# A change to a kernel

A Trainium2 kernel in raw Bass. Each change is traced through the code before it is run; then its result is given, and at the end why.

## The inputs

From the reference program:

~~~python
kernel_name = 'mk_decoder_postln_d1_seqx_r8_d5aff5'
~~~

The reference program's inputs, by name, type and shape:

~~~text
x: float32 [64, 64, 256]
ctx_2048: float32 [64, 64, 256]
mask_1xSxS2_ff0: float32 [1, 64, 64]
L0_attn_qkv: float32 [256, 768]
L0_attn_o_proj: float32 [256, 256]
L0_attn_gamma: float32 [256]
L0_attn_beta: float32 [256]
L0_xattn_Wq: float32 [256, 2048]
L0_xattn_bq: float32 [2048]
L0_xattn_Wk: float32 [256, 512]
L0_xattn_bk: float32 [512]
L0_xattn_Wv: float32 [256, 512]
L0_xattn_bv: float32 [512]
L0_xattn_Wo: float32 [2048, 256]
L0_xattn_qn_w: float32 [128]
L0_xattn_kn_w: float32 [128]
L0_ffn_gate_w: float32 [64, 256]
L0_ffn_gu_w: float32 [64, 128, 256]
L0_ffn_dp_w: float32 [64, 256, 64]
L0_ffn_sh_gate_w: float32 [64, 256]
L0_ffn_sh_up_w: float32 [64, 256]
L0_ffn_sh_down_w: float32 [256, 64]
L0_ffn_sh_gate1_w: float32 [1, 256]
~~~

## The kernel

This version passes the check below. Parts that the changes do not touch are left out, as marked.

~~~python
from collections import namedtuple
from contextlib import ExitStack
import concourse.bass as bass
from concourse import mybir
F32 = mybir.dt.float32
F32R = mybir.dt.float32r
BF16 = mybir.dt.bfloat16
I32 = mybir.dt.int32
U32 = mybir.dt.uint32
ALU = mybir.AluOpType
ACT = mybir.ActivationFunctionType
AX = mybir.AxisListType
P = 128
B, S, D = 64, 64, 256
C = D // P
N = B * S
TILES = N // P
HEADS, KV, HD = 16, 4, 128
PAIRS = HEADS // 2
QW, KW = HEADS * HD, KV * HD
EXPERTS, INNER, TOP_K = 64, 64, 8
EPAIRS = EXPERTS // 2 + 1
GROUP = 3
GROUPS = EPAIRS // GROUP
XW = 272
# ... lines 26 to 28 left out
NEAR = REGION - (N - MIDDLE * P)
FAR_ROW = 1 + EXPERTS * REGION
FAR_CHUNK, FAR_FROM, FAR_STEPS = 6, 4, 16
# ... lines 32 to 38 stand in the diff
GU_W = EPAIRS * 512 + 256
DP_W = 2 * EPAIRS * D
SHARED_FIRST = 2
# ... lines 42 to 46 left out
HI, LO = 0, 1
PASSES = ((HI, HI), (LO, HI), (HI, LO))
def decoder(nc, x, ctx, mask, qkv, o_proj, gamma, beta, wq, bq, wk, bk, wv, bv, wo, qn_w, kn_w, router, gate_up,
            down, out):
    x1_d = nc.dram_tensor("x1_scratch", [N, D], F32).ap()
    slot_d = nc.dram_tensor("slot_scratch", [SLOT_ROWS, XW], F32).ap()
# ... lines 53 to 58 stand in the diff
    kept = ExitStack()
    count = kept.enter_context(nc.sbuf_tensor("count", [P, EXPERTS], F32))
    jump = kept.enter_context(nc.sbuf_tensor("jump", [P, EXPERTS], F32))
    w8 = kept.enter_context(nc.sbuf_tensor("w8", [P, TILES, TOP_K], F32))
    weights = {name: kept.enter_context(nc.semaphore(name)) for name in ("gu_in", "dp_in", "tables_in")}
    scattered = [kept.enter_context(nc.semaphore(f"scattered{n}")) for n in range(2)]
    xrow = [kept.enter_context(nc.sbuf_tensor(f"xrow{n}", [P, XW], F32)) for n in range(2)]
    with ExitStack() as place:
        dp = place.enter_context(nc.sbuf_tensor("dp", [P, DP_W], F32))
        gu = place.enter_context(nc.sbuf_tensor("gu", [P, GU_W], F32))
# ... lines 69 to 72 left out
    attention_phase(nc, attention, x, ctx, mask, qkv, o_proj, gamma, beta, wq, bq, wk, bk, wv, bv, wo, qn_w, kn_w,
                    router, x1_d, slot_d, row_d, meta_d, place_d, first_d, bound_d, count, jump, gate_up, down, gu, dp,
                    places, rows, slot_of, weights, scattered, xrow)
    nc.clear_and_free_semaphores(list(attention.values()))
# ... lines 77 to 83 stand in the diff
def wait_alone(eng, signal, count, held):
    eng.wait_ge(signal, count)
# ... lines 86 to 106 left out
def attention_phase(nc, sig, x, ctx, mask, qkv, o_proj, gamma, beta, wq, bq, wk, bk, wv, bv, wo, qn_w, kn_w, router,
                    x1_d, slot_d, row_d, meta_d, place_d, first_d, bound_d, count, jump, gate_up, down, gu, dp,
                    places, rows, slot_of, weights, scattered, xrow):
    with ExitStack() as stack:
        def sb(name, shape, dt=F32):
            return stack.enter_context(nc.sbuf_tensor(name, shape, dt))
        wq_w = [sb(f"wq_w{n}", [P, C, QW], F32R) for n in (HI, LO)]
        wkv_w = [sb(f"wkv_w{n}", [P, C, 2 * KW], F32R) for n in (HI, LO)]
# ... lines 115 to 120 left out
        q_work = sb("q_work", [P, 2 * QW])
        bkv_b = sb("bkv_b", [P, 2 * KW])
# ... lines 123 to 131 left out
        x1t = [sb(f"x1t{n}", [P, C, P], F32R) for n in (HI, LO)]
        ctx_in = sb("ctx_in", [P, C, P])
        ctxt = [sb(f"ctxt{n}", [P, C, P], F32R) for n in (HI, LO)]
        k2 = sb("k2", [P, KV, HD])
        v2_new = sb("v2_new", [P, KW])
# ... lines 137 to 139 left out
        with nc.sbuf_tensor("wo_stage", [P, HEADS * D], F32) as wo_stage:
            pass
        o2t = [sb(f"o2t{n}", [P, HEADS, P], F32R) for n in (HI, LO)]
        with nc.sbuf_tensor("turned_home", [P, 3 * C * D], F32) as turned_home:
            pass
        wo_w = [sb(f"wo_w{n}", [P, HEADS, D], F32R) for n in (HI, LO)]
        router_w = sb("router_w", [P, C, EXPERTS + 1])
# ... lines 147 to 149 left out
        identity = sb("identity", [P, P])
# ... lines 151 to 190 left out
        x2t = sb("x2t", [P, C, P])
        logits = sb("logits", [P, EXPERTS + 1])
        top = sb("top", [P, TOP_K])
        rest = sb("rest", [P, EXPERTS])
        chosen = sb("chosen", [P, EXPERTS], BF16)
        ranks = sb("ranks", [P, EXPERTS])
        before = sb("before", [P, P], BF16)
        ones = sb("ones", [P, P], BF16)
# ... lines 199 to 215 left out
        sh_p = sb("sh_p", [P, 1])
        def bank(name, n):
# ... lines 218 to 223 stand in the diff
            if tile is not None:
                stage(tile.n, *which)
# ... lines 226 to 228 left out
        def flat(a):
            return a.rearrange("p a b -> p (a b)")
# ... lines 231 to 259 left out
        def _(sp):
# ... lines 261 to 276 left out
            def store_row(tile):
                t, slot, uses = tile
# ... lines 279 to 379 left out
        def _(pool):
# ... lines 381 to 430 left out
            def power_h1(t):
# ... lines 432 to 449 left out
            def scale_keys(t):
                pool.wait_ge(sig["k_rstd"], t + 1)
                nc.gpsimd.tensor_tensor(k2s[:, :, :], k2[:, :, :], k2_rs[:, :].unsqueeze(2).to_broadcast([P, KV, HD]),
                                        ALU.mult).then_inc(sig["k_normed"], 1)
            def bias_values(t):
                if isinstance(t, int) and t == 0:
                    pool.wait_ge(sig["small_loaded"], 16 * SMALL)
                pool.wait_ge(sig["v2_copied"], t + 1)
# ... lines 458 to 460 left out
            def scatter(tile, k):
                t, slot, uses = tile
# ... lines 463 to 467 left out
                nc.gpsimd.indirect_dma_start(
                    out=slot_d[:, :],
                    out_offset=bass.IndirectOffsetOnAxis(ap=xrow[slot][:, SLOT8 + k:SLOT8 + k + 1].bitcast(U32), axis=0),
                    in_=xrow[slot][:, :], in_offset=None, bounds_check=SLOT_ROWS - 1, oob_is_err=False)\
                    .then_inc(scattered[slot], 16)
# ... lines 473 to 481 stand in the diff
                    at_slot(f, scatter, k)
                at(e, power_h2)
                for k in range(6, TOP_K):
# ... lines 485 to 491 left out
        def _(pe):
            def transpose_in(target, source):
                for c in range(C):
                    last = nc.tensor.transpose(target[:, c * P:(c + 1) * P], source[:, c * P:(c + 1) * P],
                                               identity[:, :])
                return last
            def product(target, left, right):
                for n, (a, b) in enumerate(PASSES):
                    for c in range(C):
                        last = nc.tensor.matmul(target, left[a][:, c, :], right(b, c), start=(n == 0 and c == 0),
                                                stop=(n == len(PASSES) - 1 and c == C - 1))
                return last
            def x_transpose(t):
# ... lines 505 to 512 left out
            def self_transpose(t):
                pe.wait_ge(sig["qk_copied"], t + 1)
                for c in range(C):
                    last = nc.tensor.transpose(bank_a[:, 0, c * P:(c + 1) * P], qk[:, c * P:(c + 1) * P],
                                               identity[:, :])
                last.then_inc(sig["qk_transposed"], 1)
            def self_score(t):
                pe.wait_ge(sig["qkt_copied"], t + 1)
                for c in range(C):
                    last = nc.tensor.matmul(bank_a[:, 1, 0:P], tt[:, c, :], xnf[:, c, :], start=(c == 0),
                                            stop=(c == C - 1))
                last.then_inc(sig["self_scored"], 1)
            def self_probs_transpose(t):
                pe.wait_ge(sig["self_exp"], t + 1)
                pe.wait_ge(sig["x1_lo"], t)
                nc.tensor.transpose(bank_b[:, 0, 0:P], p1[:, :], identity[:, :]).then_inc(sig["self_pt"], 1)
            def self_attend(t):
                pe.wait_ge(sig["self_pt_copied"], t + 1)
                nc.tensor.matmul(bank_b[:, 0, 0:D], p1t[:, :], v, start=True, stop=True).then_inc(sig["self_proj"], 1)
            def x1_transpose(t):
                pe.wait_ge(sig["x1_normed"], t + 1)
                transpose_in(bank_b[:, 0, :], x1).then_inc(sig["x1_transposed"], 1)
            def query_project(t, g):
                if isinstance(t, int) and t == 0 and g == 0:
                    pe.wait_ge(sig["wq_lo"], 1)
                if g == 0:
# ... lines 539 to 572 stand in the diff
            def cross_score(t):
                pe.wait_ge(sig["kt_copied"], t + 1)
                pe.wait_ge(sig["qt_copied"], 2 * t + 2)
                for n in range(2):
                    for p in range(PAIRS):
                        last = nc.tensor.matmul(bank_c[:, n, p * S:(p + 1) * S],
                                                q2t[:, n, 2 * p:2 * p + 2, :].rearrange("p h s -> p (h s)"),
                                                k2t[:, p // 2, n * S:(n + 1) * S], start=True, stop=True)
                    last.then_inc(sig["scored"], 1)
            def cross_probs_transpose(t):
                pe.wait_ge(sig["cross_probs"], t + 1)
                pe.wait_ge(sig["h2_done"], t)
                for p in range(PAIRS):
                    last = nc.tensor.transpose(bank_d[:, p // 4, (p % 4) * P:(p % 4 + 1) * P],
                                               s2[:, p, :, :].rearrange("p a b -> p (a b)"), identity[:, :])
                last.then_inc(sig["cross_pt"], 1)
            def cross_attend(t, m):
# ... lines 590 to 594 left out
                for g in range(2 * m, 2 * m + 2):
                    for n in range(2):
                        last = nc.tensor.matmul(bank_d[:, n, (g % 2) * 256:(g % 2 + 1) * 256],
                                                v2[n * S:(n + 1) * S, g, :], p2t[n * S:(n + 1) * S, 2 * g:2 * g + 2, :],
                                                start=True, stop=True)
                last.then_inc(sig["cross_out"], 1)
            def cross_output(t):
# ... lines 602 to 604 left out
                for n, (a, b) in enumerate(PASSES):
                    for h in range(HEADS):
                        last = nc.tensor.matmul(bank_d[:, 0, 0:D], o2t[a][:, h, :], wo_w[b][:, h, :],
                                                start=(n == 0 and h == 0),
                                                stop=(n == len(PASSES) - 1 and h == HEADS - 1))
                last.then_inc(sig["cross_proj"], 1)
            def x2_transpose(tile):
# ... lines 612 to 631 stand in the diff
                at(d, query_transpose, 0)
                at_slot(f, x2_transpose)
                at(b, self_project)
# ... lines 635 to 648 stand in the diff
                at(c, query_project, 3)
                at(b, self_probs_transpose)
                at(d, cross_probs_transpose)
                at(c, key_project)
                at(c, value_project)
                at(d, cross_attend, 0)
            def fuse():
                pe.wait_ge(sig["qkv_loaded"], 16)
                for n, target in enumerate((bank_c[:, 0, :], bank_c[:, 1, :], bank_d[:, 0, :])):
                    for k in range(C):
                        for c in range(C):
                            last = nc.tensor.transpose(target[:, k * D + c * P:k * D + (c + 1) * P],
                                                       qkv_parts[:, c, n * D + k * P:n * D + (k + 1) * P], identity[:, :])
                    last.then_inc(sig["fused_turned"], 1)
                pe.wait_ge(sig["fused_copied"], 3)
                pe.wait_ge(sig["o_loaded"], 16)
                for c in range(C):
# ... lines 666 to 668 left out
                    for k in range(C):
                        last = nc.tensor.matmul(bank_d[:, c, D:2 * D], turned[2][:, k, c * P:(c + 1) * P], o_w[:, k, :],
# ... lines 671 to 676 left out
        def _(act):
            def copy(done, target, source, start, count):
                act.wait_ge(sig[start], count)
                nc.scalar.activation(target, source, ACT.Copy).then_inc(sig[done], 1)
# ... lines 681 to 690 left out
            def square_keys(t):
# ... lines 692 to 694 left out
                for g in range(KV):
                    last = nc.scalar.activation(k2s[:, g, :], k2[:, g, :], ACT.Square, accum_out=k2_ss[:, g:g + 1])
                last.then_inc(sig["k_squared"], 1)
            def x_high(t):
# ... lines 699 to 706 left out
            def copy_self_probs(t):
                copy("self_pt_copied", p1t[:, :], bank_b[:, 0, 0:P], "self_pt", t + 1)
            def x1_high(t):
                copy("x1_hi", flat(x1t[HI][:, :, :]), bank_b[:, 0, 0:D], "x1_transposed", t + 1)
            def ctx_high(t):
                act.wait_ge(sig["v2_projected"], t)
# ... lines 713 to 726 stand in the diff
                act.wait_ge(sig["k_transposed"], t + 1)
                nc.scalar.activation(flat(k2t[:, :, :]), bank_e[:, 0, :], ACT.Copy, scale=key_scale[:, :])\
                    .then_inc(sig["kt_copied"], 1)
            def copy_queries(t, n):
                copy("qt_copied", q2t[:, :, n * half:(n + 1) * half, :].rearrange("p b h s -> p h b s"),
# ... lines 732 to 742 left out
            def route_exp(t):
# ... lines 744 to 746 left out
                nc.scalar.activation(sh_e[:, :], logits[:, EXPERTS:EXPERTS + 1], ACT.Exp, scale=-1.0)\
                    .then_inc(sig["shared_exp"], 1)
            def step(a, b, c, d, e, f):
                at(b, copy_qk)
# ... lines 751 to 762 stand in the diff
                at(c, square_queries, 2)
                at(c, square_queries, 3)
# ... lines 765 to 778 left out
            act.dma_start(router_w[:, :, :], split3(router)).then_inc(sig["small_loaded"], 16)
# ... lines 780 to 786 left out
        def _(dve):
# ... lines 788 to 803 left out
            def x_norm(t):
# ... lines 805 to 807 left out
            def x_low(t):
# ... lines 809 to 833 left out
            def x1_low(t):
                low("x1_lo", flat(x1t[LO][:, :, :]), bank_b[:, 0, 0:D], flat(x1t[HI][:, :, :]), "x1_hi", t + 1)
            def ctx_low(t):
# ... lines 837 to 843 stand in the diff
                dve.wait_ge(sig[name + "_sumsq"], n1)
                nc.vector.tensor_scalar(ve, ss, 1.0 / HD, RMS_EPS, ALU.mult, ALU.add)\
                    .then_inc(sig[name + "_var"], 1)
            def key_square(t):
                dve.wait_ge(sig["k_squared"], t + 1)
                nc.vector.tensor_scalar(k2_ve[:, :], k2_ss[:, :], 1.0 / HD, RMS_EPS, ALU.mult, ALU.add)\
                    .then_inc(sig["k_var"], 1)
                if isinstance(t, int) and t == 0:
# ... lines 852 to 858 stand in the diff
                dve.wait_ge(sig["q_squared"], 4 * t + 2 * n + 2)
# ... lines 860 to 883 left out
            def cross_normalise(t):
# ... lines 885 to 887 left out
            def cross_out_low(t, m):
# ... lines 889 to 892 left out
            def x2_add(t):
                dve.wait_ge(sig["cross_proj"], t + 1)
                dve.wait_ge(sig["x1_res_loaded"], 16 * t + 16)
                nc.vector.tensor_tensor(h2[:, :], x1_res[:, :], bank_d[:, 0, 0:D], ALU.add).then_inc(sig["h2_done"], 1)
                dve.wait_ge(sig["h2_done"], t + 1)
                moments(h2, h2_stat, h2_mv, h2_ve, "h2", t + 1)
            def x2_norm(tile):
                t, slot, uses = tile
                if isinstance(t, int) and t < 2:
                    dve.wait_ge(sig["rows_numbered"], 2)
                else:
                    dve.wait_ge(scattered[slot], 16 * TOP_K * uses)
                    dve.wait_ge(sig[f"row_stored{slot}"], 16 * uses)
                normalise("x2_normed", xrow[slot][:, 0:D], h2, h2_mv, h2_rs, "h2", t + 1)
                token = xrow[slot][:, TOK:TOK + 1]
                nc.vector.tensor_scalar_add(token, token, float(2 * COLS * P)).then_inc(sig["token_named"], 1)
# ... lines 909 to 915 stand in the diff
                nc.vector.tensor_scalar_mul(top_neg[:, :], top[:, 0:1], -1.0).then_inc(sig["top_bias"], 1)
                nc.vector.match_replace(rest[:, :], top[:, :], logits[:, 0:EXPERTS], REMOVED)\
                    .then_inc(sig["top_removed"], 1)
                dve.wait_ge(sig["top_removed"], n1)
                nc.vector.tensor_tensor(chosen[:, :], rest[:, :], logits[:, 0:EXPERTS], ALU.not_equal)\
                    .then_inc(sig["top_mask"], 1)
            def route_weigh(tile):
                t, slot, uses = tile
# ... lines 924 to 926 left out
                nc.vector.tensor_tensor(rkept[:, :], rexp[:, :], chosen[:, :], ALU.mult).then_inc(sig["route_kept"], 1)
# ... lines 928 to 930 left out
                nc.vector.tensor_reduce(rsum[:, :], rkept[:, :], AX.X, ALU.add).then_inc(sig["route_sum"], 1)
                dve.wait_ge(sig["shared_plus"], n1)
                nc.vector.reciprocal(xrow[slot][:, GATE:GATE + 1], sh_p[:, :]).then_inc(sig["shared_gate"], 1)
# ... lines 934 to 939 left out
            def mid_way():
# ... lines 941 to 953 left out
                for k in range(6):
                    dve.wait_ge(sig["mid_step"], 5 + k)
                    old, new, d = scan[k % 2], scan[1 - k % 2], 1 << k
                    nc.vector.tensor_tensor(new[:, EXPERTS:], old[:, EXPERTS:], old[:, EXPERTS - d:2 * EXPERTS - d],
                                            ALU.add).then_inc(sig["mid_step"], 1)
# ... lines 959 to 965 left out
                nc.vector.tensor_tensor(jump[:, :], extra[:, :], ends[:, :], ALU.subtract).then_inc(sig["mid_step"], 1)
                dve.wait_ge(sig["mid_step"], 14)
            def place(tile):
                t, slot, uses = tile
                n1 = t + 1
                if isinstance(t, int) and t == 0:
                    dve.wait_ge(sig["tables_made"], TABLES)
# ... lines 973 to 981 stand in the diff
                    n2 = t + (1 - MIDDLE)
                    nc.vector.tensor_tensor(beyond[:, :], ranks[:, :], ends[:, :], ALU.is_ge)                        .then_inc(sig["beyond_found"], 1)
                    dve.wait_ge(sig["beyond_found"], n2)
                    nc.vector.tensor_tensor(extra[:, :], beyond[:, :], jump[:, :], ALU.mult)                        .then_inc(sig["beyond_moved"], 1)
                    dve.wait_ge(sig["beyond_moved"], n2)
                    nc.vector.tensor_tensor(ranks[:, :], ranks[:, :], extra[:, :], ALU.add).then_inc(sig["moved"], 1)
# ... lines 988 to 1061 left out
            def table_rows():
# ... lines 1063 to 1072 left out
                nc.vector.tensor_tensor(moved, far, jumped, ALU.mult).then_inc(sig["depth"], 1)
                nc.vector.tensor_tensor(skipped, far, depth, ALU.mult).then_inc(sig["depth"], 1)
            def table_starts():
                dve.wait_ge(sig["depth"], 13)
                nc.vector.scalar_tensor_tensor(back, depth, float(REGION // P), short, ALU.is_lt,
                                               ALU.mult).then_inc(sig["depth"], 1)
                nc.vector.scalar_tensor_tensor(bounds[:, 1, :], skipped, -float(P), held, ALU.mult, ALU.add)\
                    .then_inc(sig["depth"], 1)
                nc.vector.tensor_tensor(base_row, start, moved, ALU.add).then_inc(sig["depth"], 1)
# ... lines 1082 to 1087 left out
                nc.vector.scalar_tensor_tensor(bounds[:, 2, :], depth, float(P), first, ALU.mult,
                                               ALU.subtract).then_inc(sig["depth"], 1)
                nc.vector.tensor_tensor(rowi[:, :, 0], first, base_row, ALU.add).then_inc(sig["depth"], 1)
# ... lines 1091 to 1124 stand in the diff
                if i == 0:
                    dve.wait_ge(sig["causal_made"], 1)
                elif i == 2:
# ... lines 1128 to 1152 left out
x_turned x_copied gate_up_done silu_done gated inner_turned inner_copied y_ready y_copied
row_matched row_named row_bounded
# ... lines 1155 to 1161 stand in the diff
            return stack.enter_context(nc.sbuf_tensor(name, shape, dt))
# ... lines 1163 to 1173 stand in the diff
        ve = sb("ve", [P, 4])
        rs = sb("rs", [P, 4])
        minus_half = sb("minus_half4", [P, 1])
        identity = sb("identity3", [P, P])
# ... lines 1178 to 1185 left out
        column = sb("column", [P, TOP_K])
        match = [sb(f"match{n}", [P, 2, TOP_K]) for n in range(2)]
        matched = [sb(f"matched{n}", [P, 2]) for n in range(2)]
# ... lines 1189 to 1196 stand in the diff
        with nc.psum_tensor("bank_s", [P, 4, 512], F32) as bank_s:
            pass
        bank_x, bank_g, bank_i, bank_y = bank("bank_x", 2), bank("bank_g", 2), bank("bank_i", 2), bank("bank_y", 2)
        later = SHARED_STEPS - SHARED_FIRST
        order = [("shared", k) for k in range(SHARED_FIRST)]
        for n in range(SPARSE_STEPS):
# ... lines 1203 to 1219 stand in the diff
        @block.sync
        def _(sp):
# ... lines 1222 to 1229 stand in the diff
                    sp.wait_ge(sig["x_turned"], s - 7)
                    if sparse(s):
                        sp.wait_ge(sig["y_ready"], s - 7)
                    if sparse(s - 8):
                        sp.wait_ge(sig["row_named"], number(s - 8) + 1)
# ... lines 1235 to 1244 left out
            def load_sparse(s):
# ... lines 1246 to 1249 left out
                for j in range(2):
                    at = sp.snap(regs[2 * j], min_val=1, max_val=SLOT_ROWS - P)
                    sp.dma_start(x_in[s % 8][:, j, :], slot_d[bass.ds(at, P), :]).then_inc(done, 16)
# ... lines 1253 to 1255 left out
            def load(s):
# ... lines 1257 to 1259 left out
                if number(s) == 0:
                    sp.wait_ge(weights["tables_in"], 48)
                    for slot in range(2):
                        sp.wait_ge(scattered[slot], 16 * TOP_K * (TILES // 2))
                load_sparse(s)
# ... lines 1265 to 1290 stand in the diff
                load_results(t)
        @block.gpsimd
        def _(pool):
            nc.gpsimd.memset(identity[:, :], 0.0).then_inc(sig["identity_zeroed3"], 1)
# ... lines 1295 to 1297 left out
            nc.gpsimd.memset(minus_half[:, :], -0.5).then_inc(end["constants4"], 1)
# ... lines 1299 to 1326 left out
        def _(pe):
# ... lines 1328 to 1382 left out
            for s in range(STEPS + 3):
                if s < STEPS:
                    turn_x(s)
                if 0 <= s - 1 < STEPS:
                    gate_and_up(s - 1)
                if 0 <= s - 2 < STEPS:
                    turn_inner(s - 2)
# ... lines 1390 to 1400 stand in the diff
                                          stop=(n == BY_PE - 1))
                mm.then_inc(end["gathered"], 1)
            for t in range(TILES):
                gather(t)
        @block.scalar
        def _(act):
# ... lines 1407 to 1425 left out
            for s in range(STEPS + 2):
                if s < STEPS:
                    copy_x(s)
                if 0 <= s - 1 < STEPS:
                    gate(s - 1)
# ... lines 1431 to 1437 stand in the diff
                    nc.scalar.activation(weighed[t % 3][:, n, :], results[t % LOADS][:, BY_DVE + n, :], ACT.Copy,
                                         scale=w8[:, t, BY_DVE + n:BY_DVE + n + 1]).then_inc(end["weighed"], 1)
            def store(t):
                act.wait_ge(end["normed"], t + 1)
                act.dma_start(out[bass.ts(t, P), :], result[t % 4][:, :]).then_inc(end[f"out_stored{t % 4}"], 16)
            act.wait_ge(sig["w_summed"], TILES)
# ... lines 1444 to 1448 left out
            for n in range(4):
                act.wait_ge(end[f"out_stored{n}"], 16 * (TILES // 4))
        @block.vector
        def _(dve):
# ... lines 1453 to 1484 left out
            def bound_row(s):
# ... lines 1486 to 1489 left out
                if n >= 8:
                    dve.wait_ge(*y_free(steps_of["sparse", n - 8]))
# ... lines 1492 to 1494 left out
            def gate_inner(s):
# ... lines 1496 to 1498 left out
                nc.vector.tensor_tensor(inter[s % 2][:, :, :], silu[s % 2][:, :, :],
                                        bank_g[:, s % 2, 0:2 * P].rearrange("p (j x) -> p j x", j=2)[:, :, INNER:],
# ... lines 1501 to 1514 stand in the diff
            def find_weights(n):
                t, stage = n // 3, n % 3
                if n % (3 * META_TILES) == 0:
                    part_of = n // (3 * META_TILES)
                    dve.wait_ge(sig["metas_in"], 16 * (part_of + 1))
                    dve.wait_ge(sig["slots_in"], 16 * (part_of + 1))
                    own = slice(t, t + META_TILES)
                    nc.vector.tensor_copy(slots_f[:, own, :], slots[:, own, :]).then_inc(sig["slots_as_float"], 1)
# ... lines 1523 to 1535 stand in the diff
                    nc.vector.tensor_reduce(w8[:, t, :], w_match[:, :, :], AX.X, ALU.add).then_inc(sig["w_summed"], 1)
            for s in range(STEPS + 3):
                now = s < STEPS and sparse(s)
                if now and number(s) == 0:
# ... lines 1540 to 1598 left out
    gu = np.zeros((2 * EPAIRS, 2, INNER, D), np.float32)
    gu[:EXPERTS] = of("L0_ffn_gu_w").reshape(EXPERTS, 2, INNER, D)
    gu[EXPERTS, 0] = of("L0_ffn_sh_gate_w")
    gu[EXPERTS, 1] = of("L0_ffn_sh_up_w")
    gu = gu.reshape(GROUPS, GROUP, 2, 2, INNER, C, P).transpose(0, 6, 1, 3, 5, 2, 4)
    dp = np.zeros((2 * EPAIRS, D, INNER), np.float32)
    dp[:EXPERTS] = of("L0_ffn_dp_w")
    dp[EXPERTS] = of("L0_ffn_sh_down_w")
    dp = dp.reshape(GROUPS, GROUP, 2, D, INNER).transpose(0, 2, 4, 1, 3)
# ... lines 1608 to 1627 left out
~~~

## The check

Each version is built for the chip and then run in the instruction-level simulator with its race detector on. The run must end, and the outputs must be finite and agree with the reference within bounds. A version can fail by a data race, a semaphore race, a deadlock, NaN or inf, wrong values, a read of memory that it has not written, or a refusal by the build. The simulator fills memory that was never written with NaN and refuses most reads of bytes that still belong to an earlier tile.

## Change 1, to the kernel above

~~~diff
--- before.py
+++ after.py
@@ -32,7 +32,8 @@
 FAR_PAGES = FAR_CHUNK * FAR_STEPS
 assert FAR_PAGES >= EXPERTS + MIDDLE * P * TOP_K // (NEAR + 1)
 SLOT_ROWS = FAR_ROW + FAR_PAGES * P
-COLS = TOP_K + 1
+COLS = TOP_K
+KEPT = 7
 SHARED_STEPS = N // (2 * P)
 SPARSE_STEPS = (N * TOP_K // P + EXPERTS) // 2
 STEPS = SHARED_STEPS + SPARSE_STEPS
@@ -53,6 +54,7 @@
     row_d = nc.dram_tensor("token_row_scratch", [N, XW], F32).ap()
     meta_d = nc.dram_tensor("route_scratch", [N, 2 * EXPERTS], F32).ap()
     y_d = nc.dram_tensor("expert_out_scratch", [N * COLS, D], F32).ap()
+    shared_d = nc.dram_tensor("shared_out_scratch", [N, D], F32).ap()
     place_d = nc.dram_tensor("place_scratch", [TILE_ROWS, 2], I32).ap()
     first_d = nc.dram_tensor("first_scratch", [TILE_ROWS, 2], I32).ap()
     bound_d = nc.dram_tensor("bound_scratch", [3, TILE_ROWS], F32).ap()
@@ -77,7 +79,7 @@
     nc.all_engine_barrier()
     expert = {name: nc.alloc_semaphore(name) for name in EXPERT_SIGNALS}
     combine = {name: nc.alloc_semaphore(name) for name in COMBINE_SIGNALS}
-    expert_phase(nc, expert, combine, out, slot_d, row_d, meta_d, y_d, place_d, first_d, bound_d, count, jump, w8, gu, dp,
+    expert_phase(nc, expert, combine, out, slot_d, row_d, meta_d, y_d, shared_d, place_d, first_d, bound_d, count, jump, w8, gu, dp,
                  places, rows, slot_of, weights, scattered, down)
     kept.close()
 Tile = namedtuple("Tile", "n slot uses")
@@ -218,6 +220,8 @@
             return stack.enter_context(nc.psum_tensor(name, [P, n, 512], F32))
         bank_a, bank_b, bank_c, bank_d, bank_e = bank("bank_a", 2), bank("bank_b", 1), bank("bank_c", 2), \
             bank("bank_d", 2), bank("bank_e", 1)
+        bank_r = bank_b[:, 0, D:2 * D]
+        turns = [bank_c[:, 0, :], bank_c[:, 1, :], bank_e[:, 0, :]]
         def split3(w):
             return w.rearrange("(c p) n -> p c n", p=P)
         def at(tile, stage, *which):
@@ -473,9 +477,9 @@
             def step(a, b, c, d, e, f):
                 at(d, power_keys)
                 at(d, scale_keys)
-                at(c, power_h1)
                 at(d, scale_queries)
                 at(a, power_x)
+                at(c, power_h1)
                 at(a, scale_x)
                 at(d, bias_values)
                 for k in range(6):
@@ -539,34 +543,35 @@
                     pe.wait_ge(sig["x1_lo"], t + 1)
                 if g < 2:
                     pe.wait_ge(sig["cross_masked"], 2 * t)
+                elif g == 2:
+                    pe.wait_ge(sig["kt_copied"], t)
                 else:
-                    pe.wait_ge(sig["q_biased"], 4 * t + g - 1)
-                product(bank_c[:, g % 2, :], x1t, lambda b, c: wq_w[b][:, c, g * 512:(g + 1) * 512])\
+                    pe.wait_ge(sig["q_biased"], 4 * t + 1)
+                product(turns[g % 3], x1t, lambda b, c: wq_w[b][:, c, g * 512:(g + 1) * 512])\
                     .then_inc(sig["q_projected"], 1)
             def key_project(t):
                 if isinstance(t, int) and t == 0:
                     pe.wait_ge(sig["wkv_lo"], 1)
                 pe.wait_ge(sig["ctx_lo"], t + 1)
+                pe.wait_ge(sig["q_biased"], 4 * t + 2)
+                product(turns[1], ctxt, lambda b, c: wkv_w[b][:, c, 0:KW]).then_inc(sig["k_projected"], 1)
+            def value_project(t):
                 pe.wait_ge(sig["q_biased"], 4 * t + 3)
-                product(bank_c[:, 0, :], ctxt, lambda b, c: wkv_w[b][:, c, 0:KW]).then_inc(sig["k_projected"], 1)
-            def value_project(t):
-                pe.wait_ge(sig["q_biased"], 4 * t + 4)
-                product(bank_c[:, 1, :], ctxt, lambda b, c: wkv_w[b][:, c, KW:2 * KW]).then_inc(sig["v2_projected"], 1)
+                product(turns[2], ctxt, lambda b, c: wkv_w[b][:, c, KW:2 * KW]).then_inc(sig["v2_projected"], 1)
             def query_transpose(t, n):
                 pe.wait_ge(sig["q_normed_b" if n else "q_normed_a"], t + 1)
                 if n:
                     pe.wait_ge(sig["qt_copied"], 2 * t + 1)
                 else:
+                    pe.wait_ge(sig["q_biased"], 4 * t + 4)
                     pe.wait_ge(sig["k_biased"], t + 1)
-                    pe.wait_ge(sig["v2_copied"], t + 1)
                 for h in range(half):
                     last = nc.tensor.transpose(bank_c[:, h // 4, (h % 4) * P:(h % 4 + 1) * P], q2s[:, n * half + h, :],
                                                identity[:, :])
                 last.then_inc(sig["q_transposed"], 1)
             def key_transpose(t):
                 pe.wait_ge(sig["k_normed"], t + 1)
-                if not (isinstance(t, int) and t < 2):
-                    pe.wait_ge(sig["logits_copied"], t - 1)
+                pe.wait_ge(sig["v2_copied"], t + 1)
                 for g in range(KV):
                     last = nc.tensor.transpose(bank_e[:, 0, g * P:(g + 1) * P], k2s[:, g, :], identity[:, :])
                 last.then_inc(sig["k_transposed"], 1)
@@ -612,20 +617,19 @@
                 t, slot, uses = tile
                 pe.wait_ge(sig["x2_normed"], t + 1)
                 pe.wait_ge(sig["counted"], t)
-                transpose_in(bank_e[:, 0, :], xrow[slot]).then_inc(sig["x2_transposed"], 1)
+                transpose_in(bank_r, xrow[slot]).then_inc(sig["x2_transposed"], 1)
             def route_score(t):
                 pe.wait_ge(sig["x2t_copied"], t + 1)
                 for c in range(C):
-                    last = nc.tensor.matmul(bank_e[:, 0, 0:EXPERTS + 1], x2t[:, c, :], router_w[:, c, :],
+                    last = nc.tensor.matmul(bank_r[:, 0:EXPERTS + 1], x2t[:, c, :], router_w[:, c, :],
                                             start=(c == 0), stop=(c == C - 1))
                 last.then_inc(sig["routed"], 1)
             def rank(t):
                 if isinstance(t, int) and t == 0:
                     pe.wait_ge(sig["tables_made"], TABLES)
                 pe.wait_ge(sig["top_mask"], t + 1)
-                pe.wait_ge(sig["kt_copied"], min(t + 3, TILES) if isinstance(t, int) else t + 3)
-                nc.tensor.matmul(bank_e[:, 0, 0:EXPERTS], before[:, :], chosen[:, :], start=True, stop=True)
-                nc.tensor.matmul(bank_e[:, 0, EXPERTS:2 * EXPERTS], ones[:, :], chosen[:, :], start=True, stop=True)\
+                nc.tensor.matmul(bank_r[:, 0:EXPERTS], before[:, :], chosen[:, :], start=True, stop=True)
+                nc.tensor.matmul(bank_r[:, EXPERTS:2 * EXPERTS], ones[:, :], chosen[:, :], start=True, stop=True)\
                     .then_inc(sig["ranked"], 1)
             def step(a, b, c, d, e, f):
                 at(c, self_attend)
@@ -635,14 +639,14 @@
                 at(f, route_score)
                 at(b, self_transpose)
                 at(d, key_transpose)
+                at(d, query_transpose, 1)
                 at(b, self_score)
                 at(f, rank)
                 at(e, cross_attend, 1)
-                at(d, query_transpose, 1)
+                at(d, cross_score)
                 at(c, x1_transpose)
-                at(d, cross_score)
+                at(a, x_transpose)
                 at(e, cross_output)
-                at(a, x_transpose)
                 at(c, query_project, 0)
                 at(c, query_project, 1)
                 at(c, query_project, 2)
@@ -713,14 +717,14 @@
                 copy("ctx_hi", flat(ctxt[HI][:, :, :]), flat(ctx_in[:, :, :]), "ctx_loaded", 16 * t + 16)
             def copy_values(t):
                 act.wait_ge(sig["v2_biased"], t)
-                copy("v2_copied", v2_new[:, :], bank_c[:, 1, :], "v2_projected", t + 1)
+                copy("v2_copied", v2_new[:, :], turns[2], "v2_projected", t + 1)
                 if isinstance(t, int) and t == 0:
                     copy("wo_hi", flat(wo_w[HI][:, :, :]), wo_stage[:, :], "wo_loaded", 16)
             def copy_cross_probs(t):
                 copy("cross_pt_copied", flat(p2t[:, :, :]), flat(bank_d[:, :, :]), "cross_pt", t + 1)
             def copy_x2(t):
                 act.wait_ge(sig["routed"], t)
-                copy("x2t_copied", flat(x2t[:, :, :]), bank_e[:, 0, 0:D], "x2_transposed", t + 1)
+                copy("x2t_copied", flat(x2t[:, :, :]), bank_r, "x2_transposed", t + 1)
             def copy_keys(t):
                 if isinstance(t, int) and t == 0:
                     act.wait_ge(sig["key_scale"], 1)
@@ -751,12 +755,12 @@
                 at(f, route_exp)
                 at(b, copy_qkt)
                 at(d, copy_keys)
+                at(d, copy_queries, 1)
                 at(e, cross_out_high, 1)
-                at(d, copy_queries, 1)
                 at(c, x1_high)
                 at(b, self_exp)
+                at(a, x_high)
                 at(d, cross_exp)
-                at(a, x_high)
                 at(c, square_queries, 0)
                 at(c, ctx_high)
                 at(c, square_queries, 1)
@@ -837,7 +841,7 @@
                 low("ctx_lo", flat(ctxt[LO][:, :, :]), flat(ctx_in[:, :, :]), flat(ctxt[HI][:, :, :]), "ctx_hi", t + 1)
             def bias_keys(t):
                 dve.wait_ge(sig["k_projected"], t + 1)
-                nc.vector.tensor_tensor(flat(k2[:, :, :]), bank_c[:, 0, :], bkv_b[:, 0:KW], ALU.add)\
+                nc.vector.tensor_tensor(flat(k2[:, :, :]), turns[1], bkv_b[:, 0:KW], ALU.add)\
                     .then_inc(sig["k_biased"], 1)
             def mean_square(squares, ss, ve, name, n1):
                 nc.vector.tensor_reduce(ss, squares, AX.X, ALU.add).then_inc(sig[name + "_sumsq"], 1)
@@ -852,7 +856,7 @@
                     low("wo_lo", flat(wo_w[LO][:, :, :]), wo_stage[:, :], flat(wo_w[HI][:, :, :]), "wo_hi", 1)
             def query_bias(t, g):
                 dve.wait_ge(sig["q_projected"], 4 * t + g + 1)
-                nc.vector.tensor_tensor(q_work[:, g * 512:(g + 1) * 512], bank_c[:, g % 2, :],
+                nc.vector.tensor_tensor(q_work[:, g * 512:(g + 1) * 512], turns[g % 3],
                                         bq_b[:, g * 512:(g + 1) * 512], ALU.add).then_inc(sig["q_biased"], 1)
             def query_square(t, n):
                 heads = slice(n * half, (n + 1) * half)
@@ -909,7 +913,7 @@
             def route_choose(t):
                 n1 = t + 1
                 dve.wait_ge(sig["routed"], n1)
-                nc.vector.tensor_copy(logits[:, :], bank_e[:, 0, 0:EXPERTS + 1]).then_inc(sig["logits_copied"], 1)
+                nc.vector.tensor_copy(logits[:, :], bank_r[:, 0:EXPERTS + 1]).then_inc(sig["logits_copied"], 1)
                 wait_alone(dve, sig["logits_copied"], n1, sig["dve_held"])
                 nc.vector.max(top[:, :], logits[:, 0:EXPERTS]).then_inc(sig["top8"], 1)
                 dve.wait_ge(sig["top8"], n1)
@@ -973,9 +977,9 @@
                 else:
                     dve.wait_ge(sig["counted"], t)
                 dve.wait_ge(sig["ranked"], n1)
-                nc.vector.tensor_tensor(ranks[:, :], bank_e[:, 0, 0:EXPERTS], count[:, :], ALU.add)\
+                nc.vector.tensor_tensor(ranks[:, :], bank_r[:, 0:EXPERTS], count[:, :], ALU.add)\
                     .then_inc(sig["placed"], 1)
-                nc.vector.tensor_tensor(count[:, :], bank_e[:, 0, EXPERTS:2 * EXPERTS], count[:, :], ALU.add)\
+                nc.vector.tensor_tensor(count[:, :], bank_r[:, EXPERTS:2 * EXPERTS], count[:, :], ALU.add)\
                     .then_inc(sig["counted"], 1)
                 dve.wait_ge(sig["placed"], n1)
                 if half_way:
@@ -1091,34 +1095,34 @@
                 nc.vector.tensor_tensor(bounds[:, 0, :], first, base_row, ALU.add).then_inc(sig["depth"], 1)
             def step(a, b, c, d, e, f):
                 at(a, x_moments)
+                at(f, route_choose)
                 at(c, x1_add)
-                at(f, route_choose)
+                at(a, x_norm)
                 at(c, x1_norm)
-                at(a, x_norm)
                 at_slot(f, route_weigh)
+                at(e, cross_out_low, 1)
                 at(b, self_mask)
                 at_slot(f, place)
-                at(e, cross_out_low, 1)
-                at(c, x1_low)
                 at(d, cross_mask, 0)
                 at(d, cross_mask, 1)
                 at(d, cross_max)
                 at(d, cross_shift)
+                at(c, x1_low)
                 at(b, self_normalise)
+                at(a, x_low)
                 at(d, cross_sum)
+                at(e, x2_add)
                 at(c, query_bias, 0)
-                at(e, x2_add)
                 at(c, query_bias, 1)
+                at(d, cross_normalise)
                 at(c, ctx_low)
-                at(d, cross_normalise)
                 at(c, query_bias, 2)
-                at(a, x_low)
+                at(c, query_bias, 3)
                 at(c, query_square, 0)
-                at(c, query_bias, 3)
                 at_slot(e, x2_norm)
                 at(c, bias_keys)
+                at(c, query_square, 1)
                 at(c, query_norm)
-                at(c, query_square, 1)
                 at(c, key_square)
                 at(d, cross_out_low, 0)
             def ahead(i):
@@ -1155,7 +1159,7 @@
 y_stored0 y_stored1 y_stored2 y_stored3 y_scattered0 y_scattered1 y_scattered2 y_scattered3
 slots_as_float w_matched w_kept w_summed
 """.split()
-def expert_phase(nc, sig, end, out, slot_d, row_d, meta_d, y_d, place_d, first_d, bound_d, count, jump, w8, gu, dp,
+def expert_phase(nc, sig, end, out, slot_d, row_d, meta_d, y_d, shared_d, place_d, first_d, bound_d, count, jump, w8, gu, dp,
                  places, rows, slot_of, weights, scattered, down):
     with ExitStack() as stack:
         def sb(name, shape, dt=F32):
@@ -1163,11 +1167,11 @@
         LOADS = 5
         BY_PE = 4
         BY_DVE = TOP_K - BY_PE
-        results = [sb(f"results{n}", [P, COLS, D]) for n in range(LOADS)]
+        results = [sb(f"results{n}", [P, TOP_K + 1, D]) for n in range(LOADS)]
         weighed = [sb(f"weighed{n}", [P, BY_PE, D]) for n in range(3)]
         total = [sb(f"total{n}", [P, D]) for n in range(4)]
         result = [sb(f"result{n}", [P, D]) for n in range(4)]
-        sb("home_rest", [P, GU_W + DP_W - (LOADS * COLS + 3 * BY_PE + 8) * D])
+        sb("home_rest", [P, GU_W + DP_W - (LOADS * (TOP_K + 1) + 3 * BY_PE + 8) * D])
         sb("tables_home", [P, 4 * TILE_ROWS + 6 * SPARSE_STEPS])
         stat = sb("stat", [P, 2, 6])
         mv = sb("mv", [P, 4, 2])
@@ -1189,8 +1193,9 @@
         named = [sb(f"named{n}", [P, 2], U32) for n in range(2)]
         target = [sb(f"target{n}", [P, 2], U32) for n in range(8)]
         slots = sb("slots", [P, TILES, TOP_K], U32)
-        slots_f = sb("slots_f", [P, TILES, TOP_K])
-        metas = sb("metas", [P, TILES, 2 * EXPERTS])
+        slots_f = slots[:, :, :].bitcast(F32)
+        metas = sb("metas", [P, TILES // 2, 2 * EXPERTS])
+        shared_kept = sb("shared_kept", [P, 2 * KEPT, D])
         w_match = sb("w_match", [P, TOP_K, EXPERTS])
         def bank(name, n):
             return stack.enter_context(nc.psum_tensor(name, [P, n, 512], F32))
@@ -1203,17 +1208,25 @@
             order.append(("sparse", n))
             if n % 11 == 10 and n // 11 < later:
                 order.append(("shared", SHARED_FIRST + n // 11))
-        META_STEPS, META_TILES = (4, 16, 40, 68), TILES // 4
+        META_STEPS, META_TILES = (4, 16, 60, 88), TILES // 4
         steps_of = {step: s for s, step in enumerate(order)}
         def sparse(s):
             return order[s][0] == "sparse"
         def number(s):
             return order[s][1]
+        def stays(s):
+            return not sparse(s) and number(s) < KEPT
         def y_free(s):
-            uses = sum(order[k][0] == order[s][0] for k in range(s % 4, s + 1, 4))
+            while s >= 0 and stays(s):
+                s -= 4
+            if s < 0:
+                return None
+            uses = sum(order[k][0] == order[s][0] and not stays(k) for k in range(s % 4, s + 1, 4))
             if sparse(s):
                 return sig[f"y_scattered{s % 4}"], 32 * uses
             return sig[f"y_stored{s % 4}"], 16 * uses
+        def results_loaded(t):
+            return end[f"rows_in{t % LOADS}"], sum(16 if u < 2 * KEPT else 32 for u in range(t % LOADS, t + 1, LOADS))
         def rows_loaded(s):
             return sig[f"x_in{s % 8}"], sum(48 if sparse(k) else 16 for k in range(s % 8, s + 1, 8))
         block = stack.enter_context(nc.Block())
@@ -1222,8 +1235,7 @@
             def store_shared(s):
                 k = number(s)
                 sp.wait_ge(sig["y_copied"], s + 1)
-                columns = y_d.rearrange("(t k) d -> t k d", k=COLS)
-                sp.dma_start(columns[2 * P * k:2 * P * (k + 1), TOP_K, :].rearrange("(j p) d -> p j d", p=P),
+                sp.dma_start(shared_d[2 * P * k:2 * P * (k + 1), :].rearrange("(j p) d -> p j d", p=P),
                              y[s % 4][:, :, :]).then_inc(sig[f"y_stored{s % 4}"], 16)
             def free_rows(s):
                 if s >= 8:
@@ -1265,26 +1277,32 @@
             for s in range(8):
                 load(s)
             for s in range(STEPS):
-                if not sparse(s):
+                if not sparse(s) and not stays(s):
                     store_shared(s)
                 if s + 8 < STEPS:
                     load(s + 8)
                 if s in META_STEPS:
                     t = META_STEPS.index(s) * META_TILES
                     rows_of = slice(t * P, (t + META_TILES) * P)
-                    sp.dma_start(metas[:, t:t + META_TILES, :], meta_d[rows_of, :].rearrange("(t p) e -> p t e", p=P))\
+                    home = t % (2 * META_TILES)
+                    if t >= 2 * META_TILES:
+                        sp.wait_ge(sig["w_summed"], t - META_TILES)
+                    sp.dma_start(metas[:, home:home + META_TILES, :], meta_d[rows_of, :].rearrange("(t p) e -> p t e", p=P))\
                       .then_inc(sig["metas_in"], 16)
                     sp.dma_start(slots[:, t:t + META_TILES, :], row_d[rows_of, SLOT8:SLOT8 + TOP_K].bitcast(U32)
                                  .rearrange("(t p) k -> p t k", p=P)).then_inc(sig["slots_in"], 16)
             for n in range(4):
-                sp.wait_ge(sig[f"y_stored{n}"], 16 * sum(not sparse(s) for s in range(n, STEPS, 4)))
+                sp.wait_ge(sig[f"y_stored{n}"], 16 * sum(not sparse(s) and not stays(s) for s in range(n, STEPS, 4)))
             for n in range(4):
                 sp.wait_ge(sig[f"y_scattered{n}"], 32 * sum(sparse(s) for s in range(n, STEPS, 4)))
             def load_results(t):
                 if t >= LOADS:
                     sp.wait_ge(end["chained"], BY_DVE * (t - LOADS + 1))
                     sp.wait_ge(end["gathered"], t - LOADS + 1)
-                sp.dma_start(results[t % LOADS][:, :, :].rearrange("p k d -> p (k d)"),
+                if t >= 2 * KEPT:
+                    sp.dma_start(results[t % LOADS][:, TOP_K, :], shared_d[t * P:(t + 1) * P, :])\
+                      .then_inc(end[f"rows_in{t % LOADS}"], 16)
+                sp.dma_start(results[t % LOADS][:, 0:TOP_K, :].rearrange("p k d -> p (k d)"),
                              y_d[t * P * COLS:(t + 1) * P * COLS, :].rearrange("(p k) d -> p (k d)", k=COLS))\
                   .then_inc(end[f"rows_in{t % LOADS}"], 16)
             for t in range(TILES):
@@ -1390,11 +1408,12 @@
                 if 0 <= s - 3 < STEPS:
                     project(s - 3)
             def gather(t):
-                pe.wait_ge(end[f"rows_in{t % LOADS}"], 16 * (t // LOADS + 1))
+                pe.wait_ge(*results_loaded(t))
                 if t >= 4:
                     pe.wait_ge(end["chained"], BY_DVE * (t - 4) + 1)
                 sums = bank_s[:, t % 4, 0:D]
-                nc.tensor.matmul(sums, identity[:, :], results[t % LOADS][:, TOP_K, :], start=True, stop=False)
+                shared = shared_kept[:, t, :] if t < 2 * KEPT else results[t % LOADS][:, TOP_K, :]
+                nc.tensor.matmul(sums, identity[:, :], shared, start=True, stop=False)
                 for n in range(BY_PE):
                     pe.wait_ge(end["weighed"], BY_PE * t + n + 1)
                     mm = nc.tensor.matmul(sums, identity[:, :], weighed[t % 3][:, n, :], start=False,
@@ -1431,7 +1450,7 @@
                 if 0 <= s - 2 < STEPS:
                     copy_inner(s - 2)
             def weigh(t):
-                act.wait_ge(end[f"rows_in{t % LOADS}"], 16 * (t // LOADS + 1))
+                act.wait_ge(*results_loaded(t))
                 if t >= 3:
                     act.wait_ge(end["gathered"], t - 2)
                 for n in range(BY_PE):
@@ -1501,14 +1520,15 @@
                                         ALU.mult).then_inc(sig["gated"], 1)
             def copy_y(s):
                 dve.wait_ge(sig["y_ready"], s + 1)
-                if s >= 4:
+                if s >= 4 and not stays(s) and y_free(s - 4):
                     dve.wait_ge(*y_free(s - 4))
                 if sparse(s):
                     nc.vector.tensor_copy(y[s % 4][:, :, :], bank_y[:, :, 0:D])\
                         .then_inc(sig["y_copied"], 1)
                     return
+                home = shared_kept[:, 2 * number(s):2 * number(s) + 2, :] if stays(s) else y[s % 4]
                 for j in range(2):
-                    last = nc.vector.scalar_tensor_tensor(y[s % 4][:, j, :], bank_y[:, j, 0:D],
+                    last = nc.vector.scalar_tensor_tensor(home[:, j, :], bank_y[:, j, 0:D],
                                                           x_in[s % 8][:, j, GATE:GATE + 1], x_in[s % 8][:, j, 0:D],
                                                           ALU.mult, ALU.add)
                 last.then_inc(sig["y_copied"], 1)
@@ -1523,13 +1543,13 @@
                     dve.wait_ge(sig["slots_as_float"], part_of + 1)
                 wide = [P, TOP_K, EXPERTS]
                 if stage == 0:
-                    nc.vector.tensor_tensor(w_match[:, :, :], metas[:, t, 0:EXPERTS].unsqueeze(1).to_broadcast(wide),
+                    nc.vector.tensor_tensor(w_match[:, :, :], metas[:, t % (2 * META_TILES), 0:EXPERTS].unsqueeze(1).to_broadcast(wide),
                                             slots_f[:, t, :].unsqueeze(2).to_broadcast(wide), ALU.is_equal)\
                         .then_inc(sig["w_matched"], 1)
                 elif stage == 1:
                     dve.wait_ge(sig["w_matched"], t + 1)
                     nc.vector.tensor_tensor(w_match[:, :, :], w_match[:, :, :],
-                                            metas[:, t, EXPERTS:].unsqueeze(1).to_broadcast(wide), ALU.mult)\
+                                            metas[:, t % (2 * META_TILES), EXPERTS:].unsqueeze(1).to_broadcast(wide), ALU.mult)\
                         .then_inc(sig["w_kept"], 1)
                 else:
                     dve.wait_ge(sig["w_kept"], t + 1)
~~~

### Trace

1. Hunks in order.
- COLS goes from 9 to 8, KEPT = 7, and `shared_d` is new and passed on.
- `bank_r` = bank_b columns 256:512, and `turns` = bank_c[0], bank_c[1], bank_e[0].
- Pool: `power_h1` moves after `power_x`.
- PE: projections go to `turns`, with new waits in the query, key and value projections and in the two transposes. The router (transpose, score, rank) moves from bank_e to `bank_r`, and `rank` loses its `kt_copied` wait. The step order changes.
- ACT and DVE: sources follow the banks, and step orders change.
- Expert phase: `results` keeps its shape. `slots_f` becomes a bitcast of `slots`. `metas` is halved, and `shared_kept` [P,14,256] is new.
- META_STEPS moves to (4,16,60,88). `stays`, `y_free` and `results_loaded` are new or changed. `store_shared` writes `shared_d` and is skipped for kept steps. `metas` is reloaded behind `w_summed`.
- `gather`, `weigh`, `copy_y` and `find_weights` follow.

2. Do the rotating banks overwrite live data? g = 0,1,2,3 use c0, c1, e, c0; keys use c1, values use e. g=3 waits `q_biased` 4t+1 (g0 read). Keys wait 4t+2 (g1 read). Values wait 4t+3 (g2 read). g=2 waits `kt_copied` t, so the previous tile's keys have left bank_e. `query_transpose(t,0)` waits 4t+4 and `k_biased` t+1, covering c0 and c1. `key_transpose` waits `v2_copied` t+1. All closed for t = 0, a middle t and t = 31.

3. Do the new orders form a cycle? PE runs `rank(f)`, `cross_attend(e,1)`, `cross_score(d)`, `x1_transpose(c)`, `x_transpose(a)`, `cross_output(e)`. DVE runs `route_choose(f)`, `x1_add(c)`, `x_norm(a)`, `x1_norm(c)`, `cross_out_low(e,1)`, `self_mask(b)`, `place(f)`, `cross_mask(d)`. Pool gives `power_x` before `power_h1`, as DVE now consumes them. ACT copies the second query half before `cross_out_high`, which matches PE. `x_high` follows `self_exp(b)`, fed by `self_mask`, and `x_low` precedes `cross_sum`. No cycle appears in the printed waits.

4. `bank_r` bytes: `x2_transpose` waits `counted` t, `route_score` waits `x2t_copied`, and `rank` waits `top_mask`, which follows `logits_copied`. Its own columns are therefore ordered. No accumulation group is open across another one, since PE issues each pair contiguously.

5. Is the bank as a whole ordered? `x1_add(c)` on DVE reads bank_b columns 0:256, where `self_attend` wrote. DVE issues it after `route_choose(f)`, whose `top_mask` increment releases `rank(f)` on PE. `rank` writes columns 256:384 of that bank. PE work before `rank` waits on `qkt_copied`, `k_normed`, `v2_copied` and `q_normed_b`; none printed follows `x1_add(c)`. The dropped `kt_copied` wait would not supply it either. PE write and DVE read of one bank and the same quadrants are unordered.

6. A second pair: `x1_transpose(c)` waits only `x1_normed` t+1. DVE raises that before `place(f)` reads `bank_r[:, 0:EXPERTS]` and `bank_r[:, EXPERTS:2 * EXPERTS]`. PE can thus write bank_b columns 0:256 during those reads, and ACT's `x1_high` can read them. The Trainium skill's PSUM page says two engines in one bank and quadrant collide even at disjoint columns, and asks for ordering by bank. The earlier bank_e home kept these apart. Whether the detector judges by bank rather than by bytes is the uncertain part.

7. Expert order: 16 shared and 160 sparse steps, STEPS = 176. Shared 0,1 sit at s = 0,1, and shared k at 13 + 12(k-2). Kept ones are s = 0, 1, 13, 25, 37, 49, 61. `y_free(0)` walks to -4 and gives None, which `copy_y(4)` skips. `y_free(13)` walks to 9 and gives `y_scattered1` at 64 for steps 5 and 9, the last writer of `y[1]`. s = 77 waits `y_stored1` 16, from shared 7 at s = 73. Correct.

8. What went with the skipped `store_shared`? It held `sp.wait_ge(sig["y_copied"], s + 1)`, immediately before `load(s + 8)` on the same queue. `copy_y(s)` for a shared step reads `x_in[s % 8][:, j, GATE:GATE + 1]` and `x_in[s % 8][:, j, 0:D]`. For s = 0 the next writer is `load(8)`, which is sparse. `free_rows(8)` as printed waits `x_turned` 1 and `y_ready` 1; `sparse(0)` is false, so there is no `row_named` wait.

9. `y_ready` 1 is the same signal that starts `copy_y(0)` on DVE. The DMA into `x_in[0]` and the DVE read of `x_in[0]` are then both released by it. Does another load wait cover it? `tables_in` and `scattered` concern earlier work. At s = 13, `load(21)` has `x_turned` 14 and `y_ready` 14, and again no completion of `copy_y(13)`. The same holds at 25, 37, 49 and 61. Lines 1235 to 1244 are left out and could hold an else-branch; the printed waits leave the pair unordered.

10. Kept rows: `copy_y` writes `shared_kept` 2k and 2k+1, giving tiles 0..13. `gather` waits for result loads that SP issues after every `y_scattered`, and the last step is sparse, so all copies precede it. `results_loaded`: slot 0 holds t = 0,5,10 at 16 each, then 15,20,... at 32; t = 15 waits 80. Both DMAs of a slot must land for that total, and the slot's next load waits on `chained` and `gathered`.

11. `metas`: tile 16 goes to home 0 after `w_summed` 8, and tile 24 to home 8 after `w_summed` 16. Those are exactly the tiles being replaced. SP blocks at s = 60 and 88 only if `find_weights` lags; its trigger lines are partly omitted. The in-place `tensor_copy` from U32 `slots` to its F32 view has equal width and element order, and is legal.

12. Space: `metas` gives back 16*128*4 = 8192 bytes and `slots_f` 1024, while `shared_kept` takes 14*1024 = 14336. The net is 5120 more, and the total cannot be formed from the printed lines.

13. Weighing: values, deadlock and coverage of memory look sound. Two ordering gaps stand: bank_b shared by PE and DVE (steps 5, 6), met first in the attention phase, and the lost `y_copied` wait before `x_in` is reloaded (steps 8, 9). Both would be a data race. The first depends on bank-level detection, the second on omitted lines. A data race is the likeliest result.

Verdict before the run: it fails with a data race (chance of passing: 40 in 100).

### Result

The version failed with a data race.

~~~text
PsumBankConflict: PSUM bank conflict (core 0): PE WRITE(bank_b) and the earlier DVE READ(bank_b) both use PSUM bank 2, partitions 0-31, and nothing orders them: the earlier instruction is DVE instruction #135 and engine PE is only synchronized with DVE instructions through #134.
Prior Instruction I-3781 : DVE TensorScalarPtr wait:S[self_recip]>=4 out=[dt.float32@h1_set:[[256, 128], [1, 256]]] in=[dt.float32@bank_b_set:[[512, 128], [1, 256]], dt.float32@p1_rec_set:[[1, 128], [1, 1]], dt.float32@x_res_set:[[256, 128], [1, 256]]] op0=AluOpType.mult reverse0=False op1=AluOpType.add reverse1=False apply_transpose=False is_tensor_scalar_addr=False is_scalar_tensor_tensor=True is_tensor_tensor_scan=False negate_second_output=False  update:S[h1_done]++1
Current Instruction I-1766 :  PE Matmult wait:S[top_mask]>=1 out=[dt.float32@bank_b_set+256:[[512, 128], [1, 64]]] in=[dt.bfloat16@chosen_set:[[64, 128], [1, 64]], dt.bfloat16@before_set:[[128, 128], [1, 128]]] start_tensor_calc=True stop_tensor_calc=True tile_size=(128, 128) tile_position=(0, 0) 
~~~

## Trying a fix

Step 5 found it: DVE #135 is `x1_add(3)` reading `bank_b` columns 0:256; `rank(0)`, released by `top_mask` at #134, writes from 256. `rank` needs `h1_done`. Step 6's pair needs `counted` before `x1_transpose`; steps 8 and 9 need `y_copied` before reloading.

~~~diff
--- before.py
+++ after.py
@@ -536,4 +536,6 @@
             def x1_transpose(t):
                 pe.wait_ge(sig["x1_normed"], t + 1)
+                if not (isinstance(t, int) and t < 3):
+                    pe.wait_ge(sig["counted"], t - 2)
                 transpose_in(bank_b[:, 0, :], x1).then_inc(sig["x1_transposed"], 1)
             def query_project(t, g):
@@ -629,4 +631,5 @@
                     pe.wait_ge(sig["tables_made"], TABLES)
                 pe.wait_ge(sig["top_mask"], t + 1)
+                pe.wait_ge(sig["h1_done"], min(t + 4, TILES) if isinstance(t, int) else t + 4)
                 nc.tensor.matmul(bank_r[:, 0:EXPERTS], before[:, :], chosen[:, :], start=True, stop=True)
                 nc.tensor.matmul(bank_r[:, EXPERTS:2 * EXPERTS], ones[:, :], chosen[:, :], start=True, stop=True)\
@@ -1278,5 +1281,7 @@
                 load(s)
             for s in range(STEPS):
-                if not sparse(s) and not stays(s):
+                if stays(s):
+                    sp.wait_ge(sig["y_copied"], s + 1)
+                elif not sparse(s):
                     store_shared(s)
                 if s + 8 < STEPS:
~~~

Tile f = t shares a step with c = t + 3, so `h1_done` t + 4 and `counted` t - 2 name the right uses. `x1_add` needs only `self_attend`, and `place` needs work issued before `x1_transpose`, so no cycle appears. The `y_copied` wait is the one `store_shared` held. The risks are omitted waits, the `find_weights` schedule against SP's `w_summed` wait, and a hidden fault elsewhere. No buffer grows. Chance of passing: 70 in 100.

The patched version passed the check.

The run confirms the `h1_done` wait; the `counted` and `y_copied` hunks were not run alone, and the version was not run on a chip. It cures the fault and keeps the change, giving up `rank` beside `x1_add` and `x1_transpose` beside `place`. "steps 8 and 9 need `y_copied`" guessed at left-out lines; that wait may be surplus. "`x1_add` needs only `self_attend`" is false: it also waits `self_recip`.

## Why change 1 failed

The line `bank_r = bank_b[:, 0, D:2 * D]` sets the fault off, together with the move of `route_choose` ahead of `x1_add` on DVE, which leaves the read behind the `top_mask` increment. The deciding rule is order per bank and quadrant, whatever the columns; the failing run's message applies it, and so does the Trainium skill's PSUM page. Before change 1 the router sat in `bank_e`, so this pair shared no bank.

A run on a chip would suffer if the two overlapped: that page reports `PSUM_COLLISION` for a TensorE write with a VectorE read even at disjoint columns, and mostly wrong data for colliding readers. This kernel was not run on a chip.

The trace in hindsight. The verdict before the run was right, and step 5 decided it. The result settles the doubt left open in step 6, since between two engines in PSUM the detector judges by bank and quadrant, not bytes. Step 6's own pair was not reported; the patched version orders it by `counted`.

In step 13 "Two ordering gaps stand" claims too much: the runs establish one, in `bank_b`. The gap of steps 8 and 9 rests on the left-out part of `free_rows`, where an ordering wait may stand. No run reported that race, and the patched version adds the `y_copied` wait without showing that it was missing. The counts recompute: 16 + 160 = 176 steps, kept steps 0, 1, 13, 25, 37, 49, 61, `y_free(13)` at 64, slot total 80, net space 5120 bytes.

To carry over. When a change packs a PSUM user into the unused columns of another user's bank, check every pair of engines for order over the whole bank and quadrant. Take care with an access issued just after the increment that releases the other engine.
